# Reordered start-up of the attention pass: weight and input loads, the first batch's layer norm and projections, initial memsets, and the step rates of the first units

A Trainium2 kernel in Tile, reviewed for correctness before it was run.

## The reference

~~~python
import numpy as np
import jax
import jax.numpy as jnp
def _softmax(x, axis=-1):
    return jax.nn.softmax(x, axis=axis)
def _gelu(x):
    return jax.nn.gelu(x, approximate=True)
def _silu(x):
    return jax.nn.silu(x)
def _sigmoid(x):
    return jax.nn.sigmoid(x)
def _layernorm(x, axis=-1, eps=1e-05):
    m = jnp.mean(x, axis=axis, keepdims=True)
    v = jnp.var(x, axis=axis, keepdims=True)
    return (x - m) / jnp.sqrt(v + eps)
def _scatter_add(tgt, idx, src, axis=0):
    return tgt.at[idx].add(src)
def _segment_sum(src, seg, n):
    return jax.ops.segment_sum(src, seg, n)
kernel_name = 'mk_macaron_d1_jaxref_r4_257eb4'
def setup_inputs(seed: int=0):
    np.random.seed(seed)
    _w = jnp.asarray
    def _L0_attn_setup():
        import jax, jax.numpy as jnp
        import numpy as np
        MASK_VAL = -1000000000.0
        D_MODEL = 256
        N_HEADS = 16
        key = jax.random.key(seed)
        ks = jax.random.split(key, 7)
        b, n, d = (2, 512, D_MODEL)
        def xavier(k, shape):
            fan_in, fan_out = (shape[1], shape[0])
            lim = float(np.sqrt(6.0 / (fan_in + fan_out)))
            return jax.random.uniform(k, shape, jnp.float32, -lim, lim)
        return {'x': jax.random.normal(ks[0], (b, n, d), jnp.float32), 'Wq': xavier(ks[1], (d, d)), 'bq': jnp.zeros((d,), jnp.float32), 'Wkv': xavier(ks[2], (2 * d, d)), 'bkv': jnp.zeros((2 * d,), jnp.float32), 'Wo': xavier(ks[3], (d, d)), 'bo': jnp.zeros((d,), jnp.float32)}
    _L0_attn_in = _L0_attn_setup()
    def _L0_ffn_setup():
        import jax, jax.numpy as jnp
        import numpy as np
        CAPACITY_FACTOR = 1.25
        key = jax.random.key(seed)
        ks = jax.random.split(key, 6)
        B, S, H, E = (4, 1024, 256, 8)
        scale = 1.0 / np.sqrt(H)
        return {'tokens': jax.random.normal(ks[0], (B, S, H), dtype=jnp.float32), 'gate_w': jax.random.normal(ks[1], (E, H), dtype=jnp.float32) * scale, 'w1': jax.random.normal(ks[2], (E, H, H), dtype=jnp.float32) * scale, 'b1': jax.random.normal(ks[3], (E, H), dtype=jnp.float32) * 0.01, 'w2': jax.random.normal(ks[4], (E, H, H), dtype=jnp.float32) * scale, 'b2': jax.random.normal(ks[5], (E, H), dtype=jnp.float32) * 0.01}
    _L0_ffn_in = _L0_ffn_setup()
    _d = {'L0_attn_x': _L0_attn_in['x'], 'L0_attn_Wq': _L0_attn_in['Wq'], 'L0_attn_bq': _L0_attn_in['bq'], 'L0_attn_Wkv': _L0_attn_in['Wkv'], 'L0_attn_bkv': _L0_attn_in['bkv'], 'L0_attn_Wo': _L0_attn_in['Wo'], 'L0_attn_bo': _L0_attn_in['bo'], 'L0_ffn_gate_w': _L0_ffn_in['gate_w'], 'L0_ffn_w1': _L0_ffn_in['w1'], 'L0_ffn_b1': _L0_ffn_in['b1'], 'L0_ffn_w2': _L0_ffn_in['w2'], 'L0_ffn_b2': _L0_ffn_in['b2']}
    _x0 = _d['L0_attn_x']
    _d['L0_attn_x'] = jax.random.normal(jax.random.fold_in(jax.random.key(seed), 1), (8, 1024, 256), dtype=_x0.dtype)
    del _x0
    return _d
def reference(L0_attn_x, L0_attn_Wq, L0_attn_bq, L0_attn_Wkv, L0_attn_bkv, L0_attn_Wo, L0_attn_bo, L0_ffn_gate_w, L0_ffn_w1, L0_ffn_b1, L0_ffn_w2, L0_ffn_b2):
    def _L0_attn_ref(x, Wq, bq, Wkv, bkv, Wo, bo):
        import jax, jax.numpy as jnp
        import numpy as np
        MASK_VAL = -1000000000.0
        D_MODEL = 256
        N_HEADS = 16
        b, n, d = x.shape
        h = N_HEADS
        hd = d // h
        scale = hd ** (-0.5)
        q = x @ Wq.T + bq
        kv = x @ Wkv.T + bkv
        k, v = jnp.split(kv, 2, axis=-1)
        def to_heads(t):
            return t.reshape(b, n, h, hd).transpose(0, 2, 1, 3)
        q, k, v = (to_heads(q), to_heads(k), to_heads(v))
        dots = jnp.einsum('bhid,bhjd->bhij', q * scale, k)
        causal = jnp.triu(jnp.ones((n, n), bool), k=1)
        dots = jnp.where(causal, MASK_VAL, dots)
        attn = jax.nn.softmax(dots, axis=-1)
        out = jnp.einsum('bhij,bhjd->bhid', attn, v)
        out = out.transpose(0, 2, 1, 3).reshape(b, n, d)
        return out @ Wo.T + bo
    def _L0_ffn_ref(tokens, gate_w, w1, b1, w2, b2):
        import jax, jax.numpy as jnp
        import numpy as np
        CAPACITY_FACTOR = 1.25
        B, S, H = tokens.shape
        E = gate_w.shape[0]
        N = B * S
        cap = int(CAPACITY_FACTOR * N / E)
        x = tokens.reshape(N, H)
        probs = jax.nn.softmax(x @ gate_w.T, axis=-1)
        top2_w, top2_idx = jax.lax.top_k(probs, 2)
        a_e = top2_idx.reshape(-1)
        a_w = top2_w.reshape(-1)
        tok_id = jnp.arange(2 * N) // 2
        counts = jnp.bincount(a_e, length=E)
        keep = counts <= cap
        valid = keep[a_e]
        onehot = jax.nn.one_hot(a_e, E, dtype=jnp.int32)
        pos = jnp.take_along_axis(jnp.cumsum(onehot, axis=0) - 1, a_e[:, None], axis=1)[:, 0]
        p = jnp.where(valid, jnp.minimum(pos, cap - 1), cap)
        x_a = x[tok_id]
        buf = jnp.zeros((E, cap + 1, H), dtype=x.dtype).at[a_e, p].set(x_a)
        h = jax.nn.silu(jnp.einsum('ech,efh->ecf', buf, w1) + b1[:, None, :])
        y = jnp.einsum('ecf,egf->ecg', h, w2) + b2[:, None, :]
        contrib = y[a_e, p] * (a_w * valid.astype(x.dtype))[:, None]
        out = contrib.reshape(N, 2, H).sum(axis=1)
        return out.reshape(B, S, H)
    x = L0_attn_x
    x = x + 0.5 * _L0_ffn_ref(_layernorm(x, axis=-1), L0_ffn_gate_w, L0_ffn_w1, L0_ffn_b1, L0_ffn_w2, L0_ffn_b2)
    x = x + _L0_attn_ref(_layernorm(x, axis=-1), L0_attn_Wq, L0_attn_bq, L0_attn_Wkv, L0_attn_bkv, L0_attn_Wo, L0_attn_bo)
    x = x + 0.5 * _L0_ffn_ref(_layernorm(x, axis=-1), L0_ffn_gate_w, L0_ffn_w1, L0_ffn_b1, L0_ffn_w2, L0_ffn_b2)
    return x
_drawn_inputs = setup_inputs
def setup_inputs(seed=0):
    import zlib
    import numpy as np
    out = dict(_drawn_inputs(seed))
    spreads = {'L0_attn_bq': (0.0, 0.8), 'L0_attn_bkv': (0.0, 0.1), 'L0_attn_bo': (0.0, 0.1)}
    factors = {}
    for name, (base, spread) in spreads.items():
        noise = np.random.default_rng([zlib.crc32(name.encode()), seed]).standard_normal(out[name].shape)
        drawn = base * np.exp(spread * noise) if base else spread * noise
        out[name] = jnp.asarray(drawn.astype(out[name].dtype))
    for name, factor in factors.items():
        out[name] = (out[name] * factor).astype(out[name].dtype)
    return out
~~~

## The kernel before

This version passed the check below.

Parts that the change does not touch are left out, as marked.

~~~python
from collections import deque
from contextlib import ExitStack
from types import SimpleNamespace
import concourse.bass as bass
import concourse.tile as tile
from concourse import mybir
from concourse.masks import make_causal_mask, make_identity, make_upper_triangular
from concourse._compat import with_exitstack
F32 = mybir.dt.float32
F32R = mybir.dt.float32r
BF16 = mybir.dt.bfloat16
I32 = mybir.dt.int32
AF = mybir.ActivationFunctionType
ALU = mybir.AluOpType
AX = mybir.AxisListType
PSUM = bass.MemoryType.PSUM
DRAM = bass.MemoryType.DRAM
P = 128
EPS = 1e-5
MASK = -1e30
LOWEST = -3e38
TINY = 1.1754943508222875e-38
# ... lines 23 to 39 left out
):
    nc = tc.nc
    B, S, D = x.shape
    E = gate_w.shape[0]
    NTOK = B * S
    NT = NTOK // P
    TB = S // P
    DC = D // P
    NH = 16
    HD = D // NH
    NG = NH // 4
    CAP = int(1.25 * NTOK / E)
    ST = CAP // P
    assert CAP % P == 0 and DC == 2 and D == NH * HD and HD == 16
    QSCALE = HD ** -0.5
    on = SimpleNamespace(tensor=nc.tensor, vector=nc.vector, scalar=nc.scalar, gpsimd=nc.gpsimd, sync=nc.sync)
    NOSYNC = mybir.DependencyInfo(mybir.DependencyClass.NoSync, mybir.DependencyReason.DATA)
    const = ctx.enter_context(tc.tile_pool(name="const", bufs=1))
    xpool = ctx.enter_context(tc.tile_pool(name="xres", bufs=3))
    norm = ctx.enter_context(tc.tile_pool(name="norm", bufs=2))
    route = ctx.enter_context(tc.tile_pool(name="route", bufs=1))
    dram = ctx.enter_context(tc.tile_pool(name="dram", bufs=2, space=DRAM))
    spill = ctx.enter_context(tc.tile_pool(name="spill", bufs=1, space=DRAM))
    def x_tile(b, src, what):
        xb = xpool.tile([P, TB, D], F32, tag="x", name=f"x_{what}{b}")
        nc.sync.dma_start(out=xb, in_=src.rearrange("(j p) d -> p j d", p=P))
        return xb
    banks = {}
    def ffn_banks(stack, what):
        for tag, bufs in (("wide", 2), ("acc", 2), ("mm", 2)):
            banks[tag] = stack.enter_context(tc.tile_pool(name=f"ps_{tag}_{what}", bufs=bufs, space=PSUM))
    def wide(name):
        return banks["wide"].tile([P, 2, 512], F32, tag="wide", name=name)
    def acc(name):
        return banks["acc"].tile([P, 512], F32, tag="acc", name=name)
    def mm(name):
        return banks["mm"].tile([P, 512], F32, tag="mm", name=name)
    ident = const.tile([P, P], F32, name="ident")
    make_identity(nc, ident)
    ones = const.tile([P, P], F32, name="ones")
    nc.gpsimd.memset(ones, 1.0)
    half = const.tile([P, TB], F32, name="half")
    nc.gpsimd.memset(half, -0.5)
    iota_e = const.tile([P, E], F32, name="iota_e")
    nc.gpsimd.iota(iota_e, pattern=[[1, E]], base=0, channel_multiplier=0, allow_small_or_imprecise_dtypes=True)
    before_k = const.tile([P, 2, P], BF16, name="before_k")
    masked = const.tile([P, 64], BF16, name="masked")
# ... lines 87 to 98 left out
    rows = const.tile([P, 1], F32, name="rows")
# ... lines 100 to 106 left out
    take_m = const.tile([P, P], F32R, name="take_m")
    nc.vector.tensor_copy(take_m, rows.to_broadcast([P, P]))
    wqT = const.tile([P, DC, D], F32, name="wqT")
    wkT = const.tile([P, DC, D], F32, name="wkT")
    wvT = const.tile([P, DC, D + E], F32, name="wvT")
    woT = const.tile([P, DC, D + E], F32, name="woT")
    gwT = wvT[:, :, D:]
    bqT = const.tile([P, DC], F32, name="bqT")
    bkT = const.tile([P, DC], F32, name="bkT")
    bias_cols = const.tile([P, 2, DC], F32, name="bias_cols")
    gate_sum = const.tile([P, E], F32, name="gate_sum")
    gate_off = const.tile([P, E], F32, name="gate_off")
    bo_all = const.tile([P, D], F32, name="bo_all")
    xw_d = spill.tile([B, S, D], F32, name="xw_d")
    def weights(pool, bank, transpose, matmul):
        def load(src):
            wsb = pool.tile([P, DC, D], F32, tag="wsb", name="wsb", bufs=4)
            nc.scalar.dma_start(out=wsb, in_=src.rearrange("(c p) d -> p c d", p=P))
            return wsb
        wks, wqs = load(Wkv[:D]), load(Wq)
        with nc.allow_non_contiguous_dma(reason="vectors of 256"):
            for src, dst in ((bkv[:D], bkT), (bq, bqT), (bkv[D:], bias_cols[:, 0, :]), (bo, bias_cols[:, 1, :])):
                nc.scalar.dma_start(out=dst, in_=src.rearrange("(c p) -> p c", p=P))
        gsb = const.tile([E, D], F32, name="gsb")
        nc.scalar.dma_start(out=gsb, in_=gate_w)
        wvs, wos = load(Wkv[D:]), load(Wo)
        nc.scalar.dma_start(out=bo_all, in_=bo.partition_broadcast(P))
        on.vector.tensor_scalar(bqT, bqT, QSCALE, None, ALU.mult)
        def turn(wsb, dst):
            pt = bank("pt_w")
            for kc in range(DC):
                for oc in range(DC):
                    transpose(pt[:, kc * D + oc * P : kc * D + (oc + 1) * P], wsb[:, oc, kc * P : (kc + 1) * P])
            on.scalar.copy(dst, pt.rearrange("p (c d) -> p c d", c=DC))
        turn(wks, wkT)
        yield
        turn(wqs, wqT)
        yield
        pt = bank("pt_gate")
        for c in range(DC):
            transpose(pt[:, c * E : (c + 1) * E], gsb[:, c * P : (c + 1) * P], n=E)
        on.scalar.copy(gwT, pt[:, : DC * E].rearrange("p (c e) -> p c e", c=DC))
        yield
        turn(wvs, wvT[:, :, :D])
        yield
        turn(wos, woT[:, :, :D])
        yield
        pt = bank("pt_wg")
        for c in range(DC):
            for oc in range(DC):
                matmul(
                    pt[:, c * E : (c + 1) * E],
                    wos[:, oc, c * P : (c + 1) * P],
                    gwT[:, oc, :],
                    start=(oc == 0),
# ... lines 162 to 168 left out
        wide_b = pool.tile([P, 2, DC, P], F32, tag="wsb", name="wide_b", bufs=4)
        on.vector.tensor_copy(wide_b, bias_cols.unsqueeze(3).to_broadcast([P, 2, DC, P]))
        pt = bank("pt_b")
        for c in range(DC):
            matmul(pt[:, : D + E], wide_b[:, 0, c, :], woT[:, c, :], start=(c == 0), stop=(c == DC - 1))
        for c in range(DC):
            matmul(pt[:, D + E : D + 2 * E], wide_b[:, 1, c, :], gwT[:, c, :], start=(c == 0), stop=(c == DC - 1))
        on.vector.tensor_tensor(bo_all, bo_all, pt[:, :D], ALU.add)
        on.scalar.copy(gate_off, pt[:, D : D + E])
        on.vector.tensor_tensor(gate_off, gate_off, pt[:, D + E : D + 2 * E], ALU.add)
        yield
    def expert_weights(pool):
        wexp = [pool.tile([P, E, DC, D], F32, name=f"w{k + 1}T") for k in range(2)]
        for e in range(E):
            for src, dst in ((w1, wexp[0]), (w2, wexp[1])):
                wsb = pool.tile([P, DC, D], F32, tag="wsb_e", name="wsb_e", bufs=4)
                nc.scalar.dma_start(out=wsb, in_=src[e].rearrange("(c p) d -> p c d", p=P))
                pt = mm("pt_e")
                for kc in range(DC):
                    for oc in range(DC):
                        nc.tensor.transpose(
                            pt[:, kc * D + oc * P : kc * D + (oc + 1) * P],
                            wsb[:, oc, kc * P : (kc + 1) * P],
                            ident,
                        )
                nc.scalar.copy(dst[:, e].rearrange("p c d -> p (c d)"), pt)
        return wexp
    def ln_stats(xb, j, st, mv):
        on.vector.bn_stats(st[:, j, :], xb[:, j, :])
        on.vector.bn_aggr(mv[:, j, :], st[:, j, :])
    def ln_tiles(what, kind='n'):
        st = norm.tile([P, TB, 6], F32, tag=f"st{kind}", name=f"st_{what}")
        mv = norm.tile([P, TB, 2], F32, tag=f"mv{kind}", name=f"mv_{what}")
        return st, mv
    def ln_rstd(mv, what, kind='n'):
        n = mv.shape[1]
        ve = norm.tile([P, TB], F32, tag=f"ve{kind}", name=f"ve_{what}")
        on.gpsimd.tensor_scalar(ve[:, :n], mv[:, :, 1], EPS, None, ALU.add)
        rstd = norm.tile([P, TB], F32, tag=f"rstd{kind}", name=f"rstd_{what}")
        on.gpsimd.tensor_tensor(rstd[:, :n], ve[:, :n], half[:, :n], ALU.pow)
        return ve, rstd
    def ln_apply(dst, xb, j, mv, r):
        on.vector.tensor_scalar(dst, xb[:, j, :], mv[:, j, 0:1], r, ALU.subtract, ALU.mult)
    def choose(rp, tag, n, lg):
        def new(name, shape=(P, n, E), dt=F32):
            return rp.tile(list(shape), dt, tag=f"{name}{n}", name=f"{name}_{tag}")
# ... lines 215 to 271 left out
    def tally_tile(layer):
        tally = route.tile([P, TB, E], F32, tag=f"tally{layer[0]}", name=f"tally{layer}")
        nc.gpsimd.memset(tally, 0.0)
        return tally
    def any_kept(layer, tally, ps):
# ... lines 277 to 279 left out
        counts = route.tile([P, E], F32, tag="counts", name=f"counts{layer}")
        nc.vector.tensor_reduce(counts, ps[:, : TB * E].rearrange("p (t e) -> p e t", e=E), AX.X, ALU.add)
        nc.vector.tensor_scalar(counts, counts, float(CAP), None, ALU.is_le)
        some = route.tile([P, 1], F32, tag=f"some{layer}", name=f"some{layer}")
        nc.vector.tensor_reduce(some, counts, AX.X, ALU.max)
        return some
    def flag(some, what):
        word = route.tile([P, 1], I32, tag="word", name=f"word_{what}")
        nc.vector.tensor_copy(word, some)
        return nc.values_load(word[0:1, 0:1], min_val=0, max_val=1)
    def routing(layer, logits, wts, slots, idx):
        with tc.tile_pool(name=f"rt{layer}", bufs=1) as rp:
            def new(name, shape=(P, NT, E), dt=F32, bufs=None):
                return rp.tile(list(shape), dt, tag=name, name=f"{name}_{layer}", bufs=bufs)
# ... lines 294 to 297 left out
            make_upper_triangular(nc, before, val=1.0, diag=False)
            def iota(name, n, step=1, channel=0):
                t = new(name, (P, n))
                nc.gpsimd.iota(
# ... lines 302 to 359 left out
            TC = 8
# ... lines 361 to 394 left out
    def experts(layer, w1T, w2T, b1T, xn_d, y_d, idx):
        with tc.tile_pool(name=f"ex{layer}", bufs=2) as ep:
            b2_all = ep.tile([P, E, D], F32, name=f"b2_all{layer}", bufs=1)
# ... lines 398 to 401 left out
            for e in range(E):
                for s0 in range(0, ST, 4):
# ... lines 404 to 406 left out
                    xgT = ep.tile([P, DC, 512], F32, tag="xgT", name=f"xgT{tag}")
                    for j in range(0, n, 2):
                        pt = mm(f"ptx{tag}_{j}")
                        for i in range(2):
                            s = s0 + j + i
                            xg = ep.tile([P, D], F32, tag="xg", name=f"xg{layer}_{e}_{s}", bufs=8)
# ... lines 413 to 429 left out
                    hT = ep.tile([P, DC, 512], F32, tag="hT", name=f"hT{tag}")
# ... lines 431 to 440 left out
                    ysb = ep.tile([P, 4, D], F32, tag="ysb", name=f"ysb{tag}")
# ... lines 442 to 462 left out
    def gather_rows(what, t, pool, y_d, slots):
        rows = []
        for k in range(2):
            yg = pool.tile([P, D], F32, tag="yg", name=f"yg{what}_{t}_{k}", bufs=6)
# ... lines 467 to 478 left out
    def feed_forward(layer, logits, src, dst):
        stack = ExitStack()
        with stack:
            ffn_banks(stack, f"ffn{layer}")
            wpool = stack.enter_context(tc.tile_pool(name=f"wexp{layer}", bufs=1))
            wts = [wpool.tile([P, NT], F32, name=f"wt{k}_{layer}") for k in range(2)]
            slots = [wpool.tile([P, NT], I32, name=f"slot{k}_{layer}") for k in range(2)]
            idx = wpool.tile([P, E * ST], I32, name=f"idx_{layer}")
            xn_d = dram.tile([NTOK, D], F32, tag="xn_d", name=f"xn_d{layer}")
            y_d = dram.tile([E * CAP, D], F32, tag="y_d", name=f"y_d{layer}")
            wexp = expert_weights(wpool)
            b1sb = wpool.tile([E, D], F32, name="b1sb")
            nc.scalar.dma_start(out=b1sb, in_=b1)
            b1T = wpool.tile([P, DC, E], F32, name="b1T")
# ... lines 493 to 496 left out
            for b in range(B):
# ... lines 498 to 502 left out
                for j in range(TB):
                    xn = norm.tile([P, D], F32, tag="xn", name=f"xn_n{layer}_{b}_{j}", bufs=4)
# ... lines 505 to 509 left out
            for b in range(B):
                xb = x_tile(b, src[b], f"z{layer}")
                for j in range(TB):
                    t = b * TB + j
                    add_rows(gather_rows(f"z{layer}", t, wpool, y_d, slots), t, xb[:, j, :], wts)
                nc.sync.dma_start(out=dst[b].rearrange("(j p) d -> p j d", p=P), in_=xb)
    def attention(run_no, src, dst, gate0, logits, tally):
        NU = B * NG
        VW = HD + 1
        FILLS = 3
        stack = ExitStack()
        with stack:
            ps_pair = stack.enter_context(tc.tile_pool(name=f"ps_pair{run_no}", bufs=3, space=PSUM))
            ps_sum = stack.enter_context(tc.tile_pool(name=f"ps_sum{run_no}", bufs=1, space=PSUM))
            ps_bank = stack.enter_context(tc.tile_pool(name=f"ps_bank{run_no}", bufs=1, space=PSUM))
            fixed = stack.enter_context(tc.tile_pool(name=f"fixed{run_no}", bufs=1))
            ap = stack.enter_context(tc.tile_pool(name=f"attn{run_no}", bufs=2))
            ap_route = stack.enter_context(tc.tile_pool(name=f"attn_route{run_no}", bufs=1))
            passing = stack.enter_context(tc.tile_pool(name=f"passing{run_no}", bufs=2, space=DRAM))
            last = {}
            class Lane:
                def __init__(self, engine, what):
                    self.engine, self.what = engine, what
                def __getattr__(self, op):
                    call = getattr(self.engine, op)
                    def pinned(*args, **kwargs):
                        i = call(*args, **kwargs)
                        if self.what in last:
                            tc.add_manual_dep(i.ins, last[self.what], NOSYNC, reason="the source's order")
                        last[self.what] = i.ins.name
                        return i
                    return pinned
            for what in ("tensor", "vector", "scalar", "gpsimd", "sync"):
                setattr(on, what, Lane(getattr(nc, what), what))
            def pair(name):
                return ps_pair.tile([P, 2, 512], F32, tag="pair", name=name)
            spare = [True, 0]
            def bank(name):
                if spare[0]:
                    spare[1] += 1
                    if spare[1] % 2:
                        return ps_sum.tile([P, 512], F32, tag="sum", name=name)
                return ps_bank.tile([P, 512], F32, tag="bank", name=name)
# ... lines 553 to 556 left out
            def product(out, lhsT, rhs, start=True, stop=True):
                for r in range(0, P, 32):
                    matmul(out[r : r + 32], lhsT[:, r : r + 32], rhs, start, stop)
            xbs, xnTs, xns, lns, bases, ons = {}, {}, {}, {}, {}, {}
            sums_d, parts_d, invs = {}, {}, {}
            qks = [fixed.tile([P, 2, 2, S], F32R, name=f"qk{run_no}_{k}") for k in range(3)]
            negs = [
                [fixed.tile([P, 2, 5 * P], F32R, name=f"neg{run_no}_{k}_{hf}") for hf in range(2)] for k in range(2)
            ]
            mx_tiles = [
                [fixed.tile([P, 2, 2, 4, 4], F32, name=f"mx{run_no}_{k}_{hf}") for hf in range(2)] for k in range(3)
            ]
            vaugs = [fixed.tile([P, TB, NH * VW + 32 - VW], F32, name=f"vaug{run_no}_{k}") for k in range(2)]
            def read(b):
                xbs[b] = xpool.tile([P, TB, D], F32, tag="x", name=f"x_a{run_no}_{b}")
                n = TB // 2
                for j in range(0, TB, n):
                    on.sync.dma_start(
                        out=xbs[b][:, j : j + n], in_=src[b, j * P : (j + n) * P].rearrange("(j p) d -> p j d", p=P)
                    )
                    yield 10
                if b > 1:
                    side.appendleft(prepare(b))
            def normed(b, jj):
                mv, ve, rstd = lns[b]
                for j in (2 * jj, 2 * jj + 1):
                    xn = xns[b, j] = norm.tile([P, D], F32, tag="xn", name=f"xn_a{b}_{j}", bufs=4)
                    ln_apply(xn, xbs[b], j, mv, rstd[:, j : j + 1])
                    yield
                if b:
                    biased(b, jj)
            coming = {}
            def soon(b, jj):
                steps = coming[b, jj] = normed(b, jj)
                if spare[0]:
                    drain(steps)
                else:
                    side.appendleft(steps)
            def biased(b, jj):
                part = xbs[b][:, 2 * jj : 2 * jj + 2, :]
                on.gpsimd.tensor_tensor(part, part, bo_all.unsqueeze(1).to_broadcast([P, 2, D]), ALU.add)
            def biased_late(b):
                for jj in range(TB // 2):
                    biased(b, jj)
                    yield
            def prepare(b):
                st, mv = ln_tiles(f"a{b}", "a")
                for j in range(TB):
                    ln_stats(xbs[b], j, st, mv)
                    yield
                lns[b] = (mv,) + ln_rstd(mv, f"a{b}", "a")
                yield True
                yield True
                yield from normed(b, 0)
                yield from normed(b, 1)
            def enter(b):
                xnT = xnTs[b] = ap.tile([P, DC, S], F32, tag="xnT", name=f"xnT{b}", bufs=1)
                for jj in range(TB // 2):
                    drain(coming.pop((b, jj), ()))
                    while (b, 2 * jj + 1) not in xns:
                        take(side)
                        yield
                    pt = bank(f"pta{b}_{jj}")
                    for i in range(2):
                        xn = xns.pop((b, 2 * jj + i))
                        for c in range(DC):
                            o = (c * 2 + i) * P
                            if b:
                                product(pt[:, o : o + P], xn[:, c * P : (c + 1) * P], ident)
                            else:
                                transpose(pt[:, o : o + P], xn[:, c * P : (c + 1) * P])
                    on.scalar.copy(
                        xnT[:, :, 2 * jj * P : (2 * jj + 2) * P], pt.rearrange("p (c w) -> p c w", c=DC)
                    )
                    if jj + 2 < TB // 2:
                        soon(b, jj + 2)
                    yield True
            def project(b, gp):
                xnT = xnTs[b]
                parts = parts_d[b, gp] = passing.tile([2, 8, 4, HD, S], F32, tag=f"parts{gp}", name=f"parts{b}_{gp}")
                for s0 in range(0, S, 512):
                    for t, (wT, bT, scale) in enumerate(((wqT, bqT, QSCALE), (wkT, bkT, 1.0))):
# ... lines 639 to 650 left out
                        whole = ap.tile([P, 512], F32, tag="whole", name=f"whole{b}_{gp}_{s0}_{t}")
                        high = ap.tile([P, 512], F32R, tag="high", name=f"high{b}_{gp}_{s0}_{t}", bufs=3)
                        low = ap.tile([P, 512], F32R, tag="low", name=f"low{b}_{gp}_{s0}_{t}", bufs=3)
# ... lines 654 to 656 left out
                        for c in range(4):
                            part = (high, low)[c // 2 if t else c % 2]
                            on.sync.dma_start(out=parts[t, :, c, :, s0 : s0 + 512], in_=part.bitcast(F32))
                        yield True
            def fetch(u, s0=0, w=S, lag=8):
                b, g = divmod(u, NG)
                gp, k = divmod(g, 2)
                for pr in range(2):
                    for t in range(2):
                        h = 4 * k + 2 * pr
                        on.sync.dma_start(
                            out=qks[u % 3][:, t, pr, s0 : s0 + w].bitcast(F32),
                            in_=parts_d[b, gp][t, h : h + 2].rearrange("h c d s -> (h c d) s")[:, s0 : s0 + w],
                        )
                        yield lag
            def values_of(b):
                xb, xnT = xbs[b], xnTs[b]
                lg = (
                    gate0[0][:, b * TB : (b + 1) * TB, :]
                    if gate0 is not None
                    else ap_route.tile([P, TB, E], F32, tag="lg", name=f"lg{b}")
                )
                for j in range(TB):
# ... lines 680 to 690 left out
                    on.scalar.copy(
                        vaugs[b % 2][:, j, : NH * VW].rearrange("p (h r) -> p h r", r=VW)[:, :, :HD],
                        pv[:, :D].rearrange("p (h r) -> p h r", r=HD),
                    )
# ... lines 695 to 697 left out
                base = bases[b] = ap_route.tile([P, TB, E], F32, tag="base", name=f"base{b}", bufs=3)
                scaled = ap_route.tile([P, TB, E], F32, tag="scaled", name=f"scaled{b}")
# ... lines 700 to 703 left out
                std = norm.tile([P, TB], F32, tag="std", name=f"std{b}")
# ... lines 705 to 708 left out
                on.gpsimd.tensor_tensor(base, base, over_t(gate_off), ALU.add)
            def gate_first(b):
                if gate0 is not None:
                    lg = gate0[0][:, b * TB : (b + 1) * TB, :]
                    both = (yield from choose(ap_route, f"f{b}", TB, lg))[2]
                    on.vector.tensor_tensor(gate0[1], gate0[1], both, ALU.add)
            def m_steps(u):
# ... lines 716 to 768 left out
                def settle(hf):
                    mx = ap.tile([P, 4, 2, 2], F32, tag="mxr", name=f"mxr{u}_{hf}")
# ... lines 771 to 778 left out
                    neg = ap.tile([P, 4, 2, 4], F32R, tag="mneg", name=f"mneg{u}_{hf}")
# ... lines 780 to 786 left out
                    turned = ap.tile([P, 32], F32, tag="mside", name=f"mside{u}_{hf}")
# ... lines 788 to 790 left out
                def send(hf, turned):
                    rows = passing.tile([8, 512], F32, tag="rows", name=f"rows{u}_{hf}")
# ... lines 793 to 804 left out
            def e_steps(u):
# ... lines 806 to 808 left out
                def fill(hf, pieces, pTs):
# ... lines 810 to 840 left out
                    pT = ap.tile([P, 2, 512], F32, tag="pT", name="pT{}_{}_{}_{}".format(u, hf, *pieces[0][:2]), bufs=6)
# ... lines 842 to 874 left out
                def values(hf, jb, got, cut, end):
                    if hf not in pav:
                        pav[hf] = ps_sum.tile([P, 512], F32, tag="sum", name=f"pav{u}_{hf}")
# ... lines 878 to 893 left out
                    if end:
                        if g == 0 and hf == 0:
                            sums_d[b] = passing.tile([NH, 32, S], F32, tag="sums", name=f"sums{b}")
                        att = ap.tile([P, 512], F32, tag="att", name=f"att{u}_{hf}")
# ... lines 898 to 915 left out
            def divide(b, gp, hf, n=8, lags=(14, 2, 8, 16)):
                if b not in ons:
                    ons[b] = ap.tile([P, DC, S], F32, tag="on", name=f"on{b}", bufs=1)
# ... lines 919 to 922 left out
                few = ap.tile([P, 32], F32, tag="few", name=f"few{b}_{gp}_{hf}", bufs=3)
# ... lines 924 to 928 left out
                inv = passing.tile([8, 512], F32, tag="inv", name=f"inv{b}_{gp}_{hf}")
                on.sync.dma_start(out=inv[:n].rearrange("h (k s) -> h k s", s=32), in_=few[:m])
                yield lags[2]
                rs = ap.tile([P, 512], F32, tag="wsb", name=f"rs{b}_{gp}_{hf}", bufs=4)
# ... lines 933 to 939 left out
            def turned_rows(b, hf, att):
# ... lines 941 to 943 left out
                rs = ap.tile([P, 4, 4], F32, tag="last_rs", name=f"last_rs{hf}")
# ... lines 945 to 961 left out
            def leave(b, tiles=range(TB)):
# ... lines 963 to 967 left out
                for j in tiles:
# ... lines 969 to 985 left out
                    if j + 1 == TB // 2:
                        on.sync.dma_start(
                            out=dst[b, : S // 2].rearrange("(j p) d -> p j d", p=P), in_=xb[:, : TB // 2]
                        )
                    if j + 1 == TB:
                        on.sync.dma_start(
                            out=dst[b, S // 2 :].rearrange("(j p) d -> p j d", p=P), in_=xb[:, TB // 2 :]
                        )
                        xbs.pop(b)
                        bases.pop(b)
                        ons.pop(b)
                        if b + 3 < B:
                            start(read(b + 3), 4)
                        if b + 1 < B:
                            side.append(regate(b))
                    yield True
            def stats_later(xb, j, st, mv):
                ln_stats(xb, j, st, mv)
                yield
            def regate(b):
                st, mv = gate_lns.pop(b)
                engine = on.vector if b + 1 == B else on.gpsimd
                ve, rstd = ln_rstd(mv, f"g{b}", "g")
                yield True
                yield True
                lg = logits[:, b * TB : (b + 1) * TB, :]
                mean = ap_route.tile([P, TB, E], F32, tag="scaled", name=f"mean{b}")
                engine.tensor_tensor(
                    mean,
                    mv[:, :, 0].unsqueeze(2).to_broadcast([P, TB, E]),
                    gate_sum.unsqueeze(1).to_broadcast([P, TB, E]),
                    ALU.mult,
                )
                engine.tensor_tensor(lg, lg, mean, ALU.subtract)
                engine.tensor_tensor(lg, lg, rstd.unsqueeze(2).to_broadcast([P, TB, E]), ALU.mult)
                yield True
                yield True
                both = (yield from choose(ap_route, f"g{b}", TB, lg))[2]
                on.vector.tensor_tensor(tally, tally, both, ALU.add)
            def mixed(many, few):
                n = 0
                for step in many:
                    yield step
                    n += bool(step)
                    if step and n % 2 == 0:
                        for other in few:
                            yield other
                            if other:
                                break
                yield from few
            def drain(work):
                for _ in work:
                    pass
            def take(works):
                while works:
                    try:
                        return next(works[0])
                    except StopIteration:
                        works.popleft()
                return False
            drain(read(0))
            turning = weights(ap, bank, transpose, matmul) if gate0 is not None else iter(())
            next(turning, None)
            next(turning, None)
            drain(prepare(0))
            entering = enter(0)
            next(entering)
            next(entering)
            projecting = project(0, 0)
            for _ in range(8):
                next(projecting)
            drain(fetch(0, 0, 512))
            drain(entering)
            drain(projecting)
            drain(fetch(0, 512, 512))
            for pair_of in negs:
                for t in pair_of:
                    on.gpsimd.memset(t.bitcast(F32), 0.0)
            for t in vaugs:
                on.gpsimd.memset(t, 1.0)
            for pair_of in mx_tiles:
                for t in pair_of:
                    on.gpsimd.memset(t, -3.0e38)
            drain(fetch(1))
            drain(read(1))
            work = deque([turning, values_of(0)])
            side += [iter([None] * 12), biased_late(0), prepare(1)]
            timed = []
            behind = [0.0]
            last_on = []
            def gap(rate):
                n = 0
                most = 2 if len(owed) > 2 else 1
                while owed and n < most and owed[0][0] <= count[0]:
                    owed.popleft()[1]()
                    n += 1
                behind[0] += rate
                while behind[0] >= 1:
                    behind[0] -= 1
                    if take(work) and not spare[0]:
                        break
                behind[0] = min(behind[0], 4)
            def step(fill, every, rate, small):
                due()
                fill()
                count[0] += 1
                small, urgent[0] = max(small, urgent[0]), 0
                for _ in range(small):
                    if take(side):
                        break
                if count[0] % every == 0:
                    gap(rate)
            def start(steps, lag=0):
                timed.append([count[0] + (3 * lag + 2) // 4, steps])
            def due():
                for entry in list(timed):
                    while entry[0] <= count[0]:
                        lag = next(entry[1], None)
                        if lag is None:
                            timed.remove(entry)
                            break
                        entry[0] = count[0] + (3 * lag + 2) // 4
            stream = [0]
            urgent = [0]
            units = {}
            def maxima():
                v, k = divmod(stream[0], 18)
                if v == NU:
                    return
                if k == 0:
# ... lines 1116 to 1118 left out
                if k == max(done, 8) or k == 17:
                    side.appendleft(settle(int(k == 17)))
                    urgent[0] = 4
                if k == 17:
                    units.pop(v)
                stream[0] += 1
            for u in range(-1, NU):
                b, g = divmod(u, NG)
                rate, every = 17 / 12, FILLS
                if u < 0:
                    rate, every = 23 / 9, 2
                elif g == 0:
                    spare[0] = False
                    if b == 0:
                        work.append(project(0, 1))
                        rate = 8 / 3
                    if b + 1 < B:
                        work += [enter(b + 1), project(b + 1, 0)]
                        if b:
                            work.append(mixed(leave(b - 1), project(b + 1, 1)))
                        else:
                            work.append(project(b + 1, 1))
                        work.append(values_of(b + 1))
                    if b:
                        start(divide(b - 1, 1, 0), 4)
                        after[u - 1, 1] = divide(b - 1, 1, 1)
                    side.append(gate_first(b))
                elif g == 1 and b + 1 == B:
                    work.append(leave(b - 1))
                elif g == 2:
                    if b == 0:
                        start(read(2), 40)
                    if b + 1 == B:
                        start(divide(b, 0, 0), 12)
                        start(divide(b, 0, 1), 16)
                        after[u, 0] = divide(b, 1, 0, 4, (8, 1, 6, 8))
                elif g == 3:
# ... lines 1156 to 1158 left out
                    if b + 1 == B:
                        after[u - 1, 1] = divide(b, 1, 1, 4, (6, 1, 4, 5))
                        last_on.append(ap.tile([P, 4, P], F32, tag="wsb", name="last_on", bufs=4))
                        on.gpsimd.memset(last_on[0], 0.0)
                        rate = 8 / 3
                if u == 0:
                    start(fetch(2, lag=5), 26)
                elif u >= 0 and u + 2 < NU:
                    start(fetch(u + 2, lag=6), 8)
                if u < 0:
                    for _ in range(18):
                        step(maxima, every, rate, 1)
                else:
                    if u == 1:
                        for n in range(3):
                            step(maxima, every, rate, n)
                    es = deque(e_steps(u))
                    for k, which in enumerate("EMEMEM" * 6):
                        small = 3 if k % 6 in (1, 5) else 0
                        if which == "E":
                            step(es.popleft(), 2 if u + 1 == NU else every, rate, 0 if u + 1 < NU else 2)
                        elif stream[0] < 18 * NU:
                            step(maxima, every, rate, small)
                if u < 0:
                    while 0 not in bases:
                        take(work)
                elif g == NG - 1:
                    while work and u + 1 < NU:
                        drain(work.popleft())
            while owed:
                owed.popleft()[1]()
            for entry in timed:
                drain(entry[1])
            spare[0] = True
            while work:
                drain(work.popleft())
            while side:
                drain(side.popleft())
            drain(regate(B - 1))
            for what in ("tensor", "vector", "scalar", "gpsimd", "sync"):
                setattr(on, what, getattr(nc, what))
    logits = [route.tile([P, NT, E], F32, name=f"logits{k}") for k in range(2)]
    tallies = [tally_tile("0"), tally_tile("1")]
    attention(0, x, out, (logits[0], tallies[0]), logits[1], tallies[1])
    def kept_at_all(layer, tally):
        with ExitStack() as stack:
            ffn_banks(stack, f"count{layer}")
            return any_kept(layer, tally, acc(f"cnt{layer}"))
    somes = [kept_at_all(f"{k}", tallies[k]) for k in range(2)]
    either = route.tile([P, 1], F32, name="either")
    nc.vector.tensor_tensor(either, somes[0], somes[1], ALU.max)
    with tc.If(flag(either, "either") > 0):
        with tc.If(flag(somes[0], "0") > 0):
            feed_forward(0, logits[0], x, xw_d)
            tally = tally_tile("1b")
            attention(1, xw_d, out, None, logits[1], tally)
            nc.vector.tensor_copy(somes[1], kept_at_all("1b", tally))
        with tc.If(flag(somes[1], "1") > 0):
            feed_forward(1, logits[1], out, out)
_INS = [
# ... lines 1219 to 1231 left out
def kernel(**inputs):
# ... lines 1233 to 1239 left out
    for name in _INS:
        a = _np.ascontiguousarray(inputs[name])
        arrays[f"in_{name}_dram"] = a
        args.append(
            nc.dram_tensor(f"in_{name}_dram", a.shape, _mybir.dt.from_np(a.dtype), kind="ExternalInput").ap()
        )
    shape = arrays["in_L0_attn_x_dram"].shape
    args.append(nc.dram_tensor("out_0_dram", shape, F32, kind="ExternalOutput").ap())
    with _tile.TileContext(nc) as tc:
        macaron_kernel(tc, *args)
    r = _run(nc, [arrays], core_ids=[0])
    return r.results[0]["out_0_dram"]
~~~

## The change

The change shortens the lead-in of the attention pass. Weight and bias loads join the pinned order of the scalar queue, with the ones needed first issued first. Batch 0 is read in smaller pieces, and its layer norm statistics and `rstd` are computed in two halves by `prepare_first`. The rest of the weight preparation, `values_of(0)` and `prepare(1)` now finish before the unit loop. `project(0, 1)` therefore fills the lead-in unit, and the maxima stream runs three steps ahead from unit 0 instead of unit 1.

~~~diff
--- before.py
+++ after.py
@@ -120,19 +120,14 @@
     xw_d = spill.tile([B, S, D], F32, name="xw_d")
     def weights(pool, bank, transpose, matmul):
         def load(src):
             wsb = pool.tile([P, DC, D], F32, tag="wsb", name="wsb", bufs=4)
-            nc.scalar.dma_start(out=wsb, in_=src.rearrange("(c p) d -> p c d", p=P))
+            on.scalar.dma_start(out=wsb, in_=src.rearrange("(c p) d -> p c d", p=P))
             return wsb
         wks, wqs = load(Wkv[:D]), load(Wq)
         with nc.allow_non_contiguous_dma(reason="vectors of 256"):
-            for src, dst in ((bkv[:D], bkT), (bq, bqT), (bkv[D:], bias_cols[:, 0, :]), (bo, bias_cols[:, 1, :])):
-                nc.scalar.dma_start(out=dst, in_=src.rearrange("(c p) -> p c", p=P))
-        gsb = const.tile([E, D], F32, name="gsb")
-        nc.scalar.dma_start(out=gsb, in_=gate_w)
-        wvs, wos = load(Wkv[D:]), load(Wo)
-        nc.scalar.dma_start(out=bo_all, in_=bo.partition_broadcast(P))
-        on.vector.tensor_scalar(bqT, bqT, QSCALE, None, ALU.mult)
+            for src, dst in ((bkv[:D], bkT), (bq, bqT)):
+                on.scalar.dma_start(out=dst, in_=src.rearrange("(c p) -> p c", p=P))
         def turn(wsb, dst):
             pt = bank("pt_w")
             for kc in range(DC):
                 for oc in range(DC):
@@ -140,8 +135,17 @@
             on.scalar.copy(dst, pt.rearrange("p (c d) -> p c d", c=DC))
         turn(wks, wkT)
         yield
         turn(wqs, wqT)
+        gsb = const.tile([E, D], F32, name="gsb")
+        on.scalar.dma_start(out=gsb, in_=gate_w)
+        wvs, wos = load(Wkv[D:]), load(Wo)
+        on.scalar.dma_start(out=bo_all, in_=bo.partition_broadcast(P))
+        with nc.allow_non_contiguous_dma(reason="vectors of 256"):
+            for src, dst in ((bkv[D:], bias_cols[:, 0, :]), (bo, bias_cols[:, 1, :])):
+                on.scalar.dma_start(out=dst, in_=src.rearrange("(c p) -> p c", p=P))
+        yield
+        on.vector.tensor_scalar(bqT, bqT, QSCALE, None, ALU.mult)
         yield
         pt = bank("pt_gate")
         for c in range(DC):
             transpose(pt[:, c * E : (c + 1) * E], gsb[:, c * P : (c + 1) * P], n=E)
@@ -568,11 +572,12 @@
             ]
             vaugs = [fixed.tile([P, TB, NH * VW + 32 - VW], F32, name=f"vaug{run_no}_{k}") for k in range(2)]
             def read(b):
                 xbs[b] = xpool.tile([P, TB, D], F32, tag="x", name=f"x_a{run_no}_{b}")
-                n = TB // 2
-                for j in range(0, TB, n):
-                    on.sync.dma_start(
+                cuts = (0, 4, 8) if b else (0, 2, 4, 8)
+                queue = on.scalar if b == 1 else on.sync
+                for j, n in zip(cuts, (y - x for x, y in zip(cuts, cuts[1:]))):
+                    queue.dma_start(
                         out=xbs[b][:, j : j + n], in_=src[b, j * P : (j + n) * P].rearrange("(j p) d -> p j d", p=P)
                     )
                     yield 10
                 if b > 1:
@@ -608,8 +613,18 @@
                 yield True
                 yield True
                 yield from normed(b, 0)
                 yield from normed(b, 1)
+            def prepare_first():
+                st, mv = ln_tiles("a0", "a")
+                ve = norm.tile([P, TB], F32, tag="vea", name="ve_a0")
+                rstd = norm.tile([P, TB], F32, tag="rstda", name="rstd_a0")
+                lns[0] = (mv, ve, rstd)
+                for n in (slice(0, TB // 2), slice(TB // 2, TB)):
+                    for j in range(TB)[n]:
+                        ln_stats(xbs[0], j, st, mv)
+                    on.gpsimd.tensor_scalar(ve[:, n], mv[:, n, 1], EPS, None, ALU.add)
+                    on.gpsimd.tensor_tensor(rstd[:, n], ve[:, n], half[:, n], ALU.pow)
             def enter(b):
                 xnT = xnTs[b] = ap.tile([P, DC, S], F32, tag="xnT", name=f"xnT{b}", bufs=1)
                 for jj in range(TB // 2):
                     drain(coming.pop((b, jj), ()))
@@ -627,9 +642,9 @@
                                 transpose(pt[:, o : o + P], xn[:, c * P : (c + 1) * P])
                     on.scalar.copy(
                         xnT[:, :, 2 * jj * P : (2 * jj + 2) * P], pt.rearrange("p (c w) -> p c w", c=DC)
                     )
-                    if jj + 2 < TB // 2:
+                    if b and jj + 2 < TB // 2:
                         soon(b, jj + 2)
                     yield True
             def project(b, gp):
                 xnT = xnTs[b]
@@ -1046,31 +1061,38 @@
             drain(read(0))
             turning = weights(ap, bank, transpose, matmul) if gate0 is not None else iter(())
             next(turning, None)
             next(turning, None)
-            drain(prepare(0))
+            drain(read(1))
+            for t in (vaugs[0], *mx_tiles[0]):
+                on.gpsimd.memset(t, 1.0 if t is vaugs[0] else -3.0e38)
+            prepare_first()
+            for jj in range(2):
+                drain(normed(0, jj))
+            next(turning, None)
             entering = enter(0)
             next(entering)
             next(entering)
+            for jj in range(2, 4):
+                drain(normed(0, jj))
             projecting = project(0, 0)
             for _ in range(8):
                 next(projecting)
             drain(fetch(0, 0, 512))
             drain(entering)
             drain(projecting)
             drain(fetch(0, 512, 512))
+            drain(turning)
+            drain(values_of(0))
+            drain(prepare(1))
+            for t in (vaugs[1], *mx_tiles[1], *mx_tiles[2]):
+                on.gpsimd.memset(t, 1.0 if t is vaugs[1] else -3.0e38)
             for pair_of in negs:
                 for t in pair_of:
                     on.gpsimd.memset(t.bitcast(F32), 0.0)
-            for t in vaugs:
-                on.gpsimd.memset(t, 1.0)
-            for pair_of in mx_tiles:
-                for t in pair_of:
-                    on.gpsimd.memset(t, -3.0e38)
             drain(fetch(1))
-            drain(read(1))
-            work = deque([turning, values_of(0)])
-            side += [iter([None] * 12), biased_late(0), prepare(1)]
+            work = deque([project(0, 1)])
+            side += [biased_late(0), gate_first(0)]
             timed = []
             behind = [0.0]
             last_on = []
             def gap(rate):
@@ -1125,14 +1147,11 @@
             for u in range(-1, NU):
                 b, g = divmod(u, NG)
                 rate, every = 17 / 12, FILLS
                 if u < 0:
-                    rate, every = 23 / 9, 2
+                    pass
                 elif g == 0:
                     spare[0] = False
-                    if b == 0:
-                        work.append(project(0, 1))
-                        rate = 8 / 3
                     if b + 1 < B:
                         work += [enter(b + 1), project(b + 1, 0)]
                         if b:
                             work.append(mixed(leave(b - 1), project(b + 1, 1)))
@@ -1141,9 +1160,9 @@
                         work.append(values_of(b + 1))
                     if b:
                         start(divide(b - 1, 1, 0), 4)
                         after[u - 1, 1] = divide(b - 1, 1, 1)
-                    side.append(gate_first(b))
+                        side.append(gate_first(b))
                 elif g == 1 and b + 1 == B:
                     work.append(leave(b - 1))
                 elif g == 2:
                     if b == 0:
@@ -1160,17 +1179,15 @@
                         after[u - 1, 1] = divide(b, 1, 1, 4, (6, 1, 4, 5))
                         last_on.append(ap.tile([P, 4, P], F32, tag="wsb", name="last_on", bufs=4))
                         on.gpsimd.memset(last_on[0], 0.0)
                         rate = 8 / 3
-                if u == 0:
-                    start(fetch(2, lag=5), 26)
-                elif u >= 0 and u + 2 < NU:
+                if u >= 0 and u + 2 < NU:
                     start(fetch(u + 2, lag=6), 8)
                 if u < 0:
-                    for _ in range(18):
-                        step(maxima, every, rate, 1)
+                    for n in range(18):
+                        step(maxima, 2, 4 if n < 5 else 4 / 3, 1)
                 else:
-                    if u == 1:
+                    if u == 0:
                         for n in range(3):
                             step(maxima, every, rate, n)
                     es = deque(e_steps(u))
                     for k, which in enumerate("EMEMEM" * 6):
@@ -1178,12 +1195,9 @@
                         if which == "E":
                             step(es.popleft(), 2 if u + 1 == NU else every, rate, 0 if u + 1 < NU else 2)
                         elif stream[0] < 18 * NU:
                             step(maxima, every, rate, small)
-                if u < 0:
-                    while 0 not in bases:
-                        take(work)
-                elif g == NG - 1:
+                if g == NG - 1:
                     while work and u + 1 < NU:
                         drain(work.popleft())
             while owed:
                 owed.popleft()[1]()
~~~

## The check

The check is the build for the chip, then a run in the instruction-level simulator with its race detector on. The run must end, and the outputs must be finite and agree with the reference within bounds. The ways it can end:

A. it passes
B. a data race: two accesses to the same memory (SBUF, PSUM or DRAM) that nothing orders, a PSUM bank conflict among them
C. a semaphore race: a wait that different increments can meet, or an increment or clear that is not ordered with a wait and can change what the wait sees
D. deadlock or hang: instructions wait on each other for ever, whether the build finds the cycle, the simulator stops, or the run times out
E. NaN or inf turns up in an output or on the way
F. wrong values: finite, but they differ from the reference by more than the check allows
G. a read of memory that was never written or still holds another tile's data, or an access out of bounds
H. the build refuses the kernel: no space, an operand or instruction that the hardware rules do not allow, or a check of the builder such as low-precision accumulation
I. the chip stops the program with an error

## The review, before the run

**Emission order against data.** The `Lane` wrapper pins each engine to source order. A consumer emitted before its producer would be a real fault, so each moved item was checked.
- `bqT` is now scaled at the third `next(turning, None)`. That comes before `enter(0)` and `project(0, 0)`, its first reader.
- `bo_all` is final after `drain(turning)`. `biased_late(0)` and the `biased(1, jj)` calls inside `prepare(1)` come later.
- `wvT`, `gate_sum` and `gate_off` are complete before `drain(values_of(0))`.
- `gate_first(0)` reads logits that `values_of(0)` wrote, and it is queued once. For b > 0 the append now sits under `if b:`.
- The in-place add to `xbs[0]` follows all four `normed(0, jj)` calls.

**Unit −1 and `project(0, 1)`.** This deserves the least trust.
- `fetch(2)` reads `parts_d[0, 1]` and now starts about 6 counts into unit 0, where it used to start after 20. A partly emitted projection would mean reading unwritten DRAM.
- Nine gaps give 2·4 + 7·4/3 ≈ 17 takes. The projection appears to have 16 yields, since `range(8)` covers one half.
- Independently, `divmod(-1, 4)` is (−1, 3), so the new `if g == NG - 1:` also runs for u = −1 and drains `work`. The projection is fully emitted, and its `ps_sum` or `ps_bank` tile is finished with, before `spare[0] = False` and the first `pav` tile.

**Three maxima ahead at unit 0.**
- v = 1 needs `qks[1]`, which `drain(fetch(1))` filled before the loop.
- v = 2 begins at about step 35 of unit 0. `fetch(2)` issues its four DMAs at about counts 6, 11, 16 and 21.
- After unit u the stream stands at 18(u+2)+3, the same as the old steady state, so `mx_tiles` modulo 3 and `negs` modulo 2 are reused as before.
- Unit 0's `e_steps` start three steps later than before, which gives the settle and send work more room.

**Lower rate in unit 0.** `fetch(4)` in unit 2 needs `project(1, 0)`. The roughly 20 yields of `enter(1)` and `project(1, 0)` fit in about 27 gaps, even with a stop at each true yield. `project(1, 1)` is drained by the end of unit 3, before `fetch(6)`.

**Slots.**
- `xn` has 4 buffers. Four tiles for j 0–3 are consumed by two `next(entering)` calls. Four more are consumed by `drain(entering)`, and then `prepare(1)` takes four. `soon` is skipped for b = 0, so nothing is normalised twice.
- `wsb` has 4: `wks`, `wqs`, `wvs` and `wos`. `wide_b` is the fifth, after `turn(wks)` has released its slot.
- `xnT` has 1: `enter(1)` follows every read of batch 0's tile.
- `x` has 3: `read(0)`, `read(1)`, then `read(2)` later. No cycle was found.

**Initialisation.** `vaugs[0]` and `mx_tiles[0]` are set before `values_of(0)` and `maxima`. `vaugs[1]`, `mx_tiles[1]`, `mx_tiles[2]` and all `negs` are set before the loop. Nothing is dropped.

**`prepare_first`.** It uses the same tags (`vea`, `rstda`) and shapes as `ln_rstd`. Both halves are written before `normed` reads, and the tuple order (mv, ve, rstd) matches.

**Reads.** Cuts (0, 2, 4, 8) give lengths 2, 2, 4, and cuts (0, 4, 8) give 4, 4. All eight tiles are covered. The comprehension's `x` is local to it.

**Scalar-queue DMAs.** The Trainium skill's DMA page allows plain DMAs from the ACT queue. The manual edges are NoSync ordering only, and Tile still tracks the data dependences.

**Second pass.** `attention(1)` has `turning = iter(())` and `gate0` None. `next(turning, None)`, the drains and the empty `gate_first` all work.

**Numerics.** The arithmetic on each element is unchanged. Left-out lines in `values_of`, `project` and `settle` are the remaining uncertainty.

Chances: A 91%, B 1%, C 1%, D 2%, E 0.5%, F 2%, G 1.5%, H 1%, I 0%.

Forecast: A.

## The result

The version passed the check. It also gave the right result on a Trainium2 chip.

## Which parts matter

Each of these was run through the same check:

- the change without its part at lines 124 to 134 (from `nc.scalar.dma_start(out=wsb, in_=src.rearrange("(c p) d -> p c d", p=P`) of the kernel before: gave wrong values ("output 0 (8, 1024, 256): relative error 4.389e-02 (under 2e-2 is asked for); farthest at (5, 2, 2): -0.5997183322906494 for -1.1905027627944946")

## Why

**The query bias is scaled exactly once.** The one run with a part left out decides this place. The part at lines 124 to 134 does more than switch the loads to `on.scalar`. It also deletes the early `on.vector.tensor_scalar(bqT, bqT, QSCALE, None, ALU.mult)`.

The later part inserts the same line after `turn(wqs, wqT)`. Without the deletion both lines stay. `QSCALE` is `HD ** -0.5`, which is 1/4 for `HD = 16`, so the bias in `bqT` becomes bq/16 instead of bq/4.

`project` pairs `bqT` with `QSCALE`, so queries scaled by 1/4 would then carry a bias four times too small. The test draws `L0_attn_bq` with a spread of 0.8, so this is visible. The run gave finite wrong values, "relative error 4.389e-02".

The other lines doubled in that run repeat harmlessly by reading. `gsb`, `wvs`, `wos` and `bias_cols` are loaded with the same bytes, and `bo_all` is reloaded before `on.vector.tensor_tensor(bo_all, bo_all, pt[:, :D], ALU.add)`. The scale is the one doubled operation that does not repeat safely. A run that doubles only the scale was not run.

**The scale comes before its reader.** The first `next(turning, None)` ends after `turn(wks, wkT)`. The second ends at the new bare `yield` behind the loads. The third runs the scale, and it stands before `entering = enter(0)` and `projecting = project(0, 0)`. Moving that third call behind `project(0, 0)` would have projected with an unscaled bias (not run).

**`project(0, 1)` is complete before `fetch(2)`.** `fetch(2)` reads `parts_d[0, 1]`. In unit −1 a gap falls on every second of 18 steps. Two gaps at rate 4 and seven at 4/3 give about 17 takes.

The loop does not rely on that count. `divmod(-1, 4)` is (−1, 3), so `if g == NG - 1:` also holds for u = −1 and `drain(work.popleft())` finishes the projection. This also ends, before `spare[0] = False`, whatever use the left-out lines of `project` make of `ps_sum` through `bank`. Had the test excluded u = −1, the outcome would hang on the take count (not run).

**The maxima stream stays behind the fetch.** Unit −1 takes the stream to 18. Unit 0 adds 3 + 18 and ends at 39. Unit 2's maxima begin at stream 36, which is step 35 of unit 0. With lag 8, then 6, the four DMAs of `fetch(2)` are issued at about counts 6, 11, 16 and 21. Code order gives Tile the write to see, and the tracked dependence then holds the read.

**Buffers.** `xn` has four slots. Two `next(entering)` calls consume tiles 0 to 3, the next four follow, `drain(entering)` consumes those, and `prepare(1)` takes four more. `if b and jj + 2 < TB // 2:` stops `soon` from normalising batch 0 a second time.

**Initial values.** Every `vaugs`, `mx_tiles` and `negs` tile is still set before the unit loop. `vaugs[0]` is set before `values_of(0)` overwrites its value columns.

**What the evidence does not settle.** Only one part was taken out, so the need for the others is argued from code. The feed-forward and second attention pass run only under `tc.If`. The mean load is 16384/8 = 2048 against `CAP` 1280, and nothing shown says that the branch was entered. The passing check may therefore say little about `prepare_first` in `attention(1, ...)`. The left-out lines of `project`, `settle` and `e_steps` also hide some step counts.

## On a chip

The result states that this version also gave the right values on a Trainium2 chip, so the run made there came out right. The Trainium skill's VectorE page says that the flush between Vector instructions does not make a same-engine read after a write safe, so the pinned NoSync order alone would not suffice, and the waits Tile adds must carry it. Whether the conditional second pass ran on the chip is not shown.

## The review in hindsight

The forecast of A was right. The deciding step was closing the schedule suspicion with the loop itself: `divmod(-1, 4)` makes the `g == NG - 1` drain run for u = −1, so the projection does not depend on counting takes. The counts for `fetch(2)` and the maxima stream also check out.

One check was thinner than it looked. The review placed the scale of `bqT` "at the third `next(turning, None)`" and confirmed that it precedes its reader. It did not say outright that the old scale line is gone, although its Numerics item implies it. That is the half that the left-out run, by the reading above, points to, and the minus line in the diff shows it directly.

"All work" for the second pass was also a reading only.

## What to carry to other kernels

When a block is moved, match each deleted line with its inserted copy. Ask which of the lines may run twice unharmed: loads of the same bytes may if nothing has changed or read the tile in between, while an in-place scale such as `bqT` times `QSCALE` may not. For each moved in-place operation check at least that it runs after the load it changes, exactly once for that load, and before its first reader. The tests need a nonzero bias for such a slip to show.
